# A change to a kernel

A Trainium2 kernel in raw Bass. Each change is traced through the code before it is run; then its result is given, and at the end why.

## The inputs

From the reference program:

~~~python
kernel_name = 'mk_lm_tower_d2_tok_ids2048_r4_48239a'
~~~

The reference program's inputs, by name, type and shape:

~~~text
x: int32 [8, 256]
L0_tok_Wq: float32 [4, 512, 128]
L0_tok_Wk: float32 [4, 512, 128]
L0_attn_Wr: float32 [2048, 512]
L0_attn_Wk: float32 [2048, 512]
L0_attn_Wv: float32 [2048, 512]
L0_attn_Wo: float32 [512, 2048]
L0_attn_time_decay: float32 [16, 128]
L0_attn_time_first: float32 [16, 128]
L0_attn_time_mix_k: float32 [1, 1, 512]
L0_attn_time_mix_v: float32 [1, 1, 512]
L0_attn_time_mix_r: float32 [1, 1, 512]
L0_ffn_w1: float32 [2048, 512]
L0_ffn_b1: float32 [2048]
L0_ffn_w2: float32 [512, 2048]
L0_ffn_b2: float32 [512]
L1_attn_Wq: float32 [512, 2048]
L1_attn_Wk: float32 [512, 2048]
L1_attn_Wv: float32 [512, 2048]
L1_attn_Wo: float32 [2048, 512]
L1_ffn_lut: float32 [16]
L1_ffn_gate_idx: int32 [1376, 512]
L1_ffn_up_idx: int32 [1376, 512]
L1_ffn_down_idx: int32 [512, 1376]
~~~

## The kernel

This version passes the check below. Parts that the changes do not touch are left out, as marked.

~~~python
from contextlib import ExitStack
import concourse.bass as bass
from concourse import mybir
ALU = mybir.AluOpType
ACT = mybir.ActivationFunctionType
AX = mybir.AxisListType
F32 = mybir.dt.float32
F16 = mybir.dt.float16
BF16 = mybir.dt.bfloat16
I32 = mybir.dt.int32
I16 = mybir.dt.int16
P = 128
B, S, D = 8, 256, 512
KT = D // P
NTOK = B * S
NT = NTOK // P
CH = 512
NC = NTOK // CH
TPC = CH // P
LAYERS = 4
# ... lines 21 to 43 left out
RW_UNITS = NC * R_GROUPS
RW_SLOT = [(0, 3, 1, 2)[q % 4] for q in range(RW_UNITS - R_GROUPS)] + [(0, 3, 2)[q % 3] for q in range(R_GROUPS)]
# ... lines 46 to 54 left out
def build(nc, a):
    with ExitStack() as ctx:
# ... lines 57 to 78 left out
        rinv = sb("rinv", [P, 4], F32)
        work = sb("work", [P, WORK], F32)
        ps = ctx.enter_context(nc.psum_tensor("ps", [P, 8, 512], F32))
# ... lines 82 to 96 left out
        prob = w32(1024, 768)
# ... lines 98 to 117 left out
        scored, masked, row_max, exps, inv_sum, probs = (sem(x) for x in (
            "scored", "masked", "row_max", "exps", "inv_sum", "probs"))
# ... lines 120 to 146 left out
        mv_ps, mv_hi, mv_lo, mo_ps, mo_hi, mo_lo, mw_ps, mw_acc = (sem(x) for x in (
            "mv_ps", "mv_hi", "mv_lo", "mo_ps", "mo_hi", "mo_lo", "mw_ps", "mw_acc"))
        ga_ps, up_ps, silu_sb, prod_sb, gl_hi, gl_lo = (sem(x) for x in (
            "ga_ps", "up_ps", "silu_sb", "prod_sb", "gl_hi", "gl_lo"))
        out_sem, tick = (sem(x) for x in (
            "out_sem", "tick"))
        te, ve, se, ge = nc.tensor, nc.vector, nc.scalar, nc.gpsimd
        def wait_apart(eng, which, value):
            eng.wait_ge(which, value)
            eng.sem_inc(tick, 1)
        def weight_slot(stage, g):
            if stage == "ffn":
                return wa[:, g * 4096:g * 4096 + 4096]
            b_slot = planes[:, 2:4, :].rearrange("p a b -> p (a b)")
            return b_slot if g % 2 == 0 else wa[:, :]
        def halves(slot, piece, n=PW):
            at = piece * 2 * PW
            return [slot[:, at:at + n], slot[:, at + PW:at + PW + n]]
        def pe_project(u, bank, done, w, x, between=None):
            for kt in range(KT):
                if kt == 1 and between is not None:
                    between()
                for n, (i, j) in enumerate(PASSES):
                    mm = te.matmul(ps[:, bank, :], w(i, kt), x(j, kt), start=(kt == 0 and n == 0),
                                   stop=(kt == KT - 1 and n == 2))
            mm.then_inc(done, 1)
        def pe_scores(pe, u):
            pe.wait_ge(q_split, u + 1)
            pe.wait_ge(k_split, u + 1)
            for b in range(2):
                t0 = b * S
                first = ps[:, 2, b * P:b * P + P]
                second = ps[:, 3, b * S:b * S + S]
                for n, (i, j) in enumerate(PASSES):
                    te.matmul(first, qs[i][:, t0:t0 + P], ks[j][:, t0:t0 + P], start=(n == 0), stop=(n == 2))
                for n, (i, j) in enumerate(PASSES):
                    mm = te.matmul(second, qs[i][:, t0 + P:t0 + S], ks[j][:, t0:t0 + S], start=(n == 0), stop=(n == 2))
            mm.then_inc(scored, 1)
        def pe_transpose_probs(pe, u):
            pe.wait_ge(probs, u + 1)
            for b in range(2):
                for i in range(3):
                    at = b * 384 + i * P
                    mm = te.transpose(ps[:, 4 + b, i * P:i * P + P], prob[:, at:at + P], ident[:, :])
            mm.then_inc(pT_ps, 1)
        def act_q(act, u):
            act.wait_ge(q_ps, u + 1)
            se.activation(qs[0], ps[:, 0, :], ACT.Copy, scale=SCALE).then_inc(q_hi, 1)
        def act_k(act, u):
            act.wait_ge(k_ps, u + 1)
            se.activation(ks[0], ps[:, 1, :], ACT.Copy).then_inc(k_hi, 1)
        def dve_q(dve, u):
            dve.wait_ge(q_hi, u + 1)
            ve.scalar_tensor_tensor(qs[1], ps[:, 0, :], SCALE, qs[0], ALU.mult, ALU.subtract).then_inc(q_split, 1)
        def dve_k(dve, u):
            dve.wait_ge(k_hi, u + 1)
            ve.tensor_tensor(ks[1], ps[:, 1, :], ks[0], ALU.subtract).then_inc(k_split, 1)
        def dve_max(dve, u):
            dve.wait_ge(scored, u + 1)
            mask = causal.rearrange("p (b k) -> p b k", b=1).to_broadcast([P, 2, P])
            for x in (ps[:, 2, 0:S].rearrange("p (b k) -> p b k", b=2), ps[:, 3, :].rearrange("p (b k) -> p b k", b=2)[:, :, P:S]):
                ins = ve.tensor_tensor(x, x, mask, ALU.add)
            ins.then_inc(masked, 1)
            dve.wait_ge(masked, u + 1)
            ve.tensor_reduce(nmax[:, 0:2], ps[:, 2, 0:S].rearrange("p (b k) -> p b k", b=2), AX.X, ALU.max, negate=True)
            ve.tensor_reduce(nmax[:, 2:4], ps[:, 3, :].rearrange("p (b k) -> p b k", b=2), AX.X, ALU.max, negate=True).then_inc(row_max, 1)
        def act_exp(act, u):
            act.wait_ge(row_max, u + 1)
            for b in range(2):
                x = ps[:, 2, b * P:b * P + P]
                se.activation(x, x, ACT.Exp, bias=nmax[:, b:b + 1], accum_out=rsum[:, b:b + 1])
                x = ps[:, 3, b * S:b * S + S]
                last = se.activation(x, x, ACT.Exp, bias=nmax[:, 2 + b:3 + b], accum_out=rsum[:, 2 + b:3 + b])
            last.then_inc(exps, 1)
# ... lines 221 to 233 stand in the diff
            se.activation(pT[0].rearrange("p (b k) -> p b k", b=2), pT_view, ACT.Copy).then_inc(pT_hi, 1)
        def dve_pT(dve, u):
            dve.wait_ge(pT_hi, u + 1)
            ve.tensor_tensor(pT[1].rearrange("p (b k) -> p b k", b=2), pT_view,
                             pT[0].rearrange("p (b k) -> p b k", b=2), ALU.subtract).then_inc(pT_split, 1)
        TOK = [(0, 0), (0, 1), (1, 0), (0, 2), (1, 1), (2, 0), (0, 3), (1, 2), (2, 1), (3, 0), (1, 3), (2, 2), (3, 1), (2, 3), (3, 2), (3, 3)]
        def nth(l, c, layers):
            return sum(x in layers for x, _ in TOK[:TOK.index((l, c)) + 1])
        OUT_AT = [TOK.index((LAYERS - 1, c)) + 1 for c in range(NC)]
        def outs_before(u):
            return TPC * sum(x < u for x in OUT_AT)
        LN_UNIT = OUT_AT[0] + 2
        TOK_W = wa[:, 8192:16384].rearrange("p (i l q k d) -> p i l q k d", i=2, l=LAYERS, q=2, k=KT)
        def chunk_rows(half_, c, which):
            return act_T(4 + half_)[:, which:which + 3:2, c * CH:c * CH + 384]
        def p_rows(half_, c, b):
            return act_T(4 + half_)[:, 2 * b, c * CH:c * CH + 384]
        def p_cols(half_, c, b):
            return act_T(4 + half_)[:, 2 * b + 1, c * CH:c * CH + 384]
        def ew_tile(l, half_, tt):
            at = l % 2 * 8192 + tt * 512 + half_ * 256
            return h16[:, at:at + 256]
        def ew_pair(l, half_, c, b):
            at = l % 2 * 8192 + (c * TPC + 2 * b) * 512
            return h16[:, at:at + 1024].rearrange("p (t i d) -> p t i d", t=2, i=2)[:, :, half_, :]
        h16 = h_flat.bitcast(F16)
        def tok_project0(pe, u, c, q, bank, done):
            if q == 0:
                pe.wait_ge(enc_lo, KT * (c + 1))
                pe.wait_ge(w_ready, 1)
            pe_project(u, bank, done, lambda i, kt: TOK_W[:, i, 0, q, kt, :], lambda j, kt: tokT[j][:, kt, c * CH:c * CH + CH])
        def tok_project(pe, u):
            l, c = TOK[u]
            if u > OUT_AT[0]:
                pe.wait_ge(to_free, outs_before(u - 1))
            if l == 0:
                tok_project0(pe, u, c, 0, 0, q_ps)
                tok_project0(pe, u, c, 1, 1, k_ps)
                return
            if l == 1:
                pe.wait_ge(pT_split, TOK.index((0, c)) + 1)
            else:
                pe.wait_ge(pt_lo, nth(l - 1, c, (1, 2, 3)))
            pe.wait_ge(ew_lo, 2 * nth(l - 1, c, (0, 1, 2)))
            for q, done in ((0, q_ps), (1, k_ps)):
                for b in range(2):
                    for n, (i, j) in enumerate(PASSES):
                        te.matmul(ps[:, q, b * S:b * S + S], ew_tile(l, i, c * TPC + 2 * b)[:, q * P:q * P + P],
                                  p_cols(j, c, b)[:, 0:S], start=(n == 0), stop=False)
                    for n, (i, j) in enumerate(PASSES):
                        mm = te.matmul(ps[:, q, b * S + P:b * S + S], ew_tile(l, i, c * TPC + 2 * b + 1)[:, q * P:q * P + P],
                                       p_cols(j, c, b)[:, S:384], start=False, stop=(n == 2))
                mm.then_inc(done, 1)
        def tok_ew(pe, u, b):
            l, c = TOK[u]
            k = nth(l, c, (0, 1, 2)) - 1
            if b == 0:
                pe.wait_ge(enc_lo, KT * (c + 1))
                pe.wait_ge(w_ready, l + 2)
                if outs_before(u + 1) > 0:
                    pe.wait_ge(to_free, outs_before(u + 1))
                if u > LN_UNIT:
                    pe.wait_ge(ln_done, TPC)
                if u > 0 and nth(*TOK[u - 1], (1, 2)) > 0:
                    pe.wait_ge(pr_lo, nth(*TOK[u - 1], (1, 2)))
            if k > 0:
                pe.wait_ge(ew_lo, 2 * k - 1 + b)
            for z in range(2):
                tt = c * TPC + 2 * b + z
                for kt in range(KT):
                    for n, (i, j) in enumerate(PASSES):
                        mm = te.matmul(ps[:, 6 + b, z * S:z * S + S].rearrange("p (q d) -> p q d", q=2),
                                       tokT[j][:, kt, tt * P:tt * P + P], TOK_W[:, i, l + 1, :, kt, :],
                                       start=(kt == 0 and n == 0), stop=(kt == KT - 1 and n == 2))
            mm.then_inc(ew_ps, 1)
        def tok_pt(pe, u):
# ... lines 310 to 315 left out
            for b in range(2):
                at, t0 = ps[:, 4 + b, :], b * 384
                for n, (x, y) in enumerate(PASSES):
                    te.matmul(at[:, 0:S], p_rows(x, c, b)[:, 0:P], pT[y][:, t0:t0 + S], start=(n == 0), stop=False)
                for n, (x, y) in enumerate(PASSES):
                    te.matmul(at[:, P:S], p_rows(x, c, b)[:, P:S], pT[y][:, t0 + S:t0 + 384], start=False, stop=(n == 2))
                for n, (x, y) in enumerate(PASSES):
                    mm = te.matmul(at[:, S:384], p_rows(x, c, b)[:, S:384], pT[y][:, t0 + S:t0 + 384], start=(n == 0), stop=(n == 2))
            mm.then_inc(pt_ps, 1)
        def tok_pr(pe, u):
            l, c = TOK[u]
            for b in range(2):
                pe.wait_ge(ew_lo, 2 * nth(l, c, (0, 1, 2)) - 1 + b)
                at, t0 = ps[:, 6 + b, :], b * 384
                for n, (x, y) in enumerate(PASSES):
                    te.matmul(at[:, P:384], pT[y][:, t0 + S:t0 + 384], p_rows(x, c, b)[:, P:384], start=(n == 0), stop=False)
                for n, (x, y) in enumerate(PASSES):
                    te.matmul(at[:, P:S], pT[y][:, t0 + P:t0 + S], p_rows(x, c, b)[:, 0:P], start=False, stop=(n == 2))
# ... lines 334 to 337 left out
        def tok_out(pe, c):
# ... lines 339 to 346 left out
            for n, i in enumerate(TOK_OUT):
# ... lines 348 to 351 left out
                terms = [(k0, P if late else 0)] + ([(k0 + 1, S)] if late else [])
# ... lines 353 to 384 left out
        def ln_dve_x(dve, f, c, j):
# ... lines 386 to 391 left out
            ve.tensor_scalar(ln_x(e), h[:, tt, :].rearrange("p (k t) -> p k t", k=2), mv[:, tt, 0:1], rstd[:, tt:tt + 1], ALU.subtract,
                             ALU.mult).then_inc(ln_x_ready, 1)
# ... lines 394 to 401 left out
        def ln_act(act, f, c, j):
# ... lines 403 to 406 left out
            se.activation(tokT[0][:, :, tt * P:tt * P + P], src, ACT.Copy).then_inc(ln_hi, 1)
# ... lines 408 to 476 left out
        def at_most(value, most):
            if isinstance(value, int):
                return value
            return nc.s_assert_within(value, 0, most, skip_runtime_bounds_check_because="the last pair skips the branch")
# ... lines 481 to 526 left out
        def rw_act(act, c, n):
# ... lines 528 to 531 left out
            se.activation(r_buf, ps[:, 0, :], ACT.Sigmoid).then_inc(r_sb, 1)
# ... lines 533 to 535 left out
            se.activation(k_buf, ps[:, 1, :], ACT.Copy).then_inc(k_sb, 1)
# ... lines 537 to 539 left out
            se.activation(oT[t % 4][0], o_buf, ACT.Copy).then_inc(o_hi, 1)
# ... lines 541 to 550 left out
        def rw_dve(dve, c, n):
# ... lines 552 to 554 left out
            ve.tensor_tensor(kv_buf[:, :, 1:257], k_buf.rearrange("p (b t) -> p b t", b=2),
                             ps[:, 2, :].rearrange("p (b t) -> p b t", b=2), ALU.mult).then_inc(kv_sb, 1)
# ... lines 557 to 559 left out
            w = wdec[:, n:n + 1].to_broadcast([P, S])
            for b in range(2):
                ins = ve.tensor_tensor_scan(s_buf[:, b, 1:257], w, kv_buf[:, b, 1:257], 0.0, ALU.mult, ALU.add)
# ... lines 563 to 566 left out
            ve.scalar_tensor_tensor(o_buf.rearrange("p (b t) -> p b t", b=2), kv_buf[:, :, 1:257], par[:, C_FIRST + n:C_FIRST + n + 1],
                                    s_buf[:, :, 0:256], ALU.mult, ALU.add).then_inc(s_sb, 1)
            dve.wait_ge(s_sb, t + 1)
            dve.wait_ge(r_sb, t + 1)
            ve.tensor_tensor(o_buf, o_buf, r_buf, ALU.mult).then_inc(o32_sb, 1)
# ... lines 572 to 610 left out
        def dec_block(dve, i):
# ... lines 612 to 635 left out
            for b, n in ((0, 4), (1, 2), (2, 1)):
                pairs = dec_v[:, 0:8:8 // (2 * n), :].rearrange("p (n two) c -> p n two c", two=2)
                mask = dec_m[b].rearrange("p (n c) -> p n c", n=1).to_broadcast([P, n, DEC])
# ... lines 639 to 675 left out
        def gdec_dve_pick(dve, b):
            dve.wait_ge(gdec_leaf, b + 1)
            for i, n in enumerate((4, 2, 1)):
                kept, other = gdec_pairs(b, n)
                mask = gdec_m[i].rearrange("p (n c) -> p n c", n=1).to_broadcast([P, n, DEC])
# ... lines 681 to 683 left out
        def gdec_pool_split(pool, b):
# ... lines 685 to 688 left out
            ge.tensor_scalar(hi, x, 1.0, 0.0, ALU.mult, ALU.add).then_inc(gsplit, 1)
            pool.wait_ge(gsplit, b + 1)
            ge.tensor_tensor(lo, x, hi, ALU.subtract).then_inc(gfree, 1)
        def split(pool, k, before, dst, nth, n=PW):
            wait_apart(pool, stg_full[k], 16 + before * 16)
            for x in range(0, n, CH):
                ins = ge.tensor_scalar(dst[0][:, x:x + CH], stg[:, k, x:x + CH], 1.0, 0.0, ALU.mult, ALU.add)
# ... lines 696 to 739 left out
        def ff_act(act, t):
# ... lines 741 to 745 left out
            se.activation(f32_buf[t % 2], ps[:, t % 3, :], ACT.Gelu, bias=par[:, C_B1 + t % HEADS:C_B1 + t % HEADS + 1]).then_inc(g32, 1)
# ... lines 747 to 749 left out
            se.activation(gT[t % FF_BUF][0], f32_buf[t % 2], ACT.Copy).then_inc(g_hi, 1)
# ... lines 751 to 815 left out
        def ternary(pool, k, before, which, dst, nth):
# ... lines 817 to 819 left out
            for q in parts:
                ins = ge.tensor_scalar(x[:, q], x[:, q], wsc[:, 4 + which:5 + which], magic, ALU.mult, ALU.add)
            ins.then_inc(pool_chain, 1)
            pool.wait_ge(pool_chain, nth * 2 + PC_FF + 1)
            for q in parts:
                ins = ge.tensor_scalar(x[:, q], x[:, q], -magic, 1.0, ALU.add, ALU.mult)
# ... lines 826 to 832 left out
        MU = LAYERS * NC
# ... lines 834 to 836 left out
        def mo_u(p, s, j):
            return p * 32 + MU + 4 * s + j
        def mo_q(pe, p, s, j, which, between=None):
            g, c = s // 4, s % 4
            slot = weight_slot("moba", g)
            u = mo_u(p, s, j)
# ... lines 843 to 861 left out
            pe.wait_ge(mw_acc, p * 32 + 4 * s + tt + 4)
            q = (s - 1) % 2
            pairs = [(oH[q][j][x][:, tt * P:tt * P + P], halves(prev_slot, 3)[y][:, j * D:j * D + D]) for j in range(4) for x, y in PASSES]
            for z, (x, y) in enumerate(pairs):
                mm = te.matmul(ps[:, FB, :], x, y, start=(z == 0), stop=(z == len(pairs) - 1))
            mm.then_inc(mw_ps, 1)
        TAIL_BANK = [FB, 0, 1, 2]
        def mo_out_tail(pe, tt, slot):
            n = MO_PAIRS * 32
            if tt == 0:
                pe.wait_ge(mo_lo, n)
                pe.wait_ge(mw_acc, n + 4)
            pairs = [(oH[1][j][x][:, tt * P:tt * P + P], halves(slot, 3)[y][:, j * D:j * D + D]) for j in range(4) for x, y in PASSES]
            for z, (x, y) in enumerate(pairs):
                mm = te.matmul(ps[:, TAIL_BANK[tt], :], x, y, start=(z == 0), stop=(z == len(pairs) - 1))
            mm.then_inc(mw_ps, 1)
        def mo_pv(pe, p, s, j):
            u = mo_u(p, s, j)
            pe.wait_ge(pT_split, u + 1)
            for b in range(2):
                for z, (x, y) in enumerate(PASSES):
                    te.matmul(ps[:, OB, b * S:b * S + S], vT[s % 2][x][:, 2 * b, j * P:j * P + P], pT[y][:, b * 384:b * 384 + S],
                              start=(z == 0), stop=False)
                for z, (x, y) in enumerate(PASSES):
                    mm = te.matmul(ps[:, OB, b * S + P:b * S + S], vT[s % 2][x][:, 2 * b + 1, j * P:j * P + P],
                                   pT[y][:, b * 384 + S:b * 384 + 384], start=False, stop=(z == 2))
            mm.then_inc(mo_ps, 1)
        def mo_rounds(eng, body):
            with eng.Fori(0, MO_PAIRS) as p:
                for s in range(8):
                    nstep = (p, s + 1) if s < 7 else (p + 1, 0)
                    cond = None if s < 7 else p < MO_PAIRS - 1
                    for j in range(4):
                        nround = (p, s, j + 1) if j < 3 else (*nstep, 0)
                        body(p, s, j, nround, nstep, cond if j == 3 else None, cond)
        def mo_pe(pe, p, s, j, nround, nstep, rcond, scond):
            u = mo_u(p, s, j)
            with Maybe(pe, rcond):
                mo_q(pe, *nround, 0)
            with Maybe(pe, scond):
                mo_v(pe, *nstep, j)
            if rcond is None:
                mo_q(pe, *nround, 1, lambda: pe_transpose_probs(pe, u))
            else:
                pe_transpose_probs(pe, u)
                with Maybe(pe, rcond):
                    mo_q(pe, *nround, 1)
            if s == 0 and j == 0:
                pe.wait_ge(ln_done, 48)
            mo_pv(pe, p, s, j)
            with Maybe(pe, (p > 0) if s == 0 else None):
                if s < 7:
                    pe.wait_ge(mv_lo, p * 32 + 4 * (s + 1) + j + 1)
                else:
                    with Maybe(pe, scond):
                        pe.wait_ge(mv_lo, p * 32 + 4 * (s + 1) + j + 1)
                mo_out(pe, p, s, j, weight_slot("moba", ((s - 1) % 8) // 4))
            with Maybe(pe, rcond):
                pe_scores(pe, mo_u(*nround))
        def mo_act_v(act, p, s, j):
            n = p * 32 + 4 * s + j
            act.wait_ge(mv_ps, n + 1)
            se.activation(vT[s % 2][0][:, j, :], ps[:, VB, :], ACT.Copy).then_inc(mv_hi, 1)
        def mo_act(act, p, s, j, nround, nstep, rcond, scond):
            u = mo_u(p, s, j)
            with Maybe(act, rcond):
                act_q(act, mo_u(*nround))
            with Maybe(act, scond):
                mo_act_v(act, *nstep, j)
            act_pT(act, u)
            with Maybe(act, rcond):
                act_k(act, mo_u(*nround))
            n = p * 32 + 4 * s + j
            act.wait_ge(mo_ps, n + 1)
# ... lines 936 to 941 stand in the diff
            ve.tensor_tensor(vT[s % 2][1][:, j, :], ps[:, VB, :], vT[s % 2][0][:, j, :], ALU.subtract).then_inc(mv_lo, 1)
        def mo_dve_acc(dve, p, s, tt, bank=FB):
            dve.wait_ge(mw_ps, p * 32 + 4 * s + tt + 5)
            x = h[:, ((s - 1) % 4) * TPC + tt, :]
            ve.tensor_tensor(x, ps[:, bank, :], x, ALU.add).then_inc(mw_acc, 1)
        def mo_dve(dve, p, s, j, nround, nstep, rcond, scond):
            u = mo_u(p, s, j)
            with Maybe(dve, rcond):
                dve_q(dve, mo_u(*nround))
            with Maybe(dve, scond):
                mo_dve_v(dve, *nstep, j)
            dve_pT(dve, u)
            with Maybe(dve, rcond):
                dve_k(dve, mo_u(*nround))
            n = p * 32 + 4 * s + j
            dve.wait_ge(mo_hi, n + 1)
            ve.tensor_tensor(oH[s % 2][j][1], ps[:, OB, :], oH[s % 2][j][0], ALU.subtract).then_inc(mo_lo, 1)
            with Maybe(dve, (p > 0) if s == 0 else None):
                mo_dve_acc(dve, p, s, j)
            with Maybe(dve, rcond):
                dve_max(dve, mo_u(*nround))
                dve_norm(dve, mo_u(*nround))
        GL_T = [(g, c) for g in range(3) for c in range(NC)]
        def gl_base(t):
            return sum(G_TILES[g] for g, _ in GL_T[:t])
        sg_buf = [w32(i * 512, 512) for i in range(2)]
        hT = [[[w16(1024 + ((q * 4 + m) * 2 + i) * 256, 512) for i in range(2)] for m in range(4)] for q in range(2)]
        def glu_halves(g, piece):
            if g < 2:
                return halves(weight_slot("glu", g), piece)
            if piece == 2:
                return [stg[:, 0, i * 1024:i * 1024 + 1024].bitcast(F16) for i in range(2)]
            slot = weight_slot("glu", 1 - piece)
            return [slot[:, 6 * PW + i * PW:7 * PW + i * PW] for i in range(2)]
        def gl_rows(g, m):
            return G_LAST if g == 2 and m == 2 else P
        def gl_pe_proj(pe, t):
            g, c = GL_T[t]
            if c == 0 and g < 2:
                pe.wait_ge(w_ready, WR_GL + 3 * g + 3)
            elif c == 0:
                pe.wait_ge(gfree, GDEC_BLOCKS)
            for m in range(G_TILES[g]):
                n = gl_base(t) + m
                if n >= 2:
                    pe.wait_ge(prod_sb, n - 1)
                W = G_TILES[g] * P
                for piece, done in ((0, ga_ps), (1, up_ps)):
                    bank = 2 * (n % 2) + piece
                    for kt in range(KT):
                        for z, (i, j) in enumerate(PASSES):
                            at = kt * W + m * P
                            mm = te.matmul(ps[:, bank, :], glu_halves(g, piece)[i][:, at:at + P],
                                           tokT[j][:, kt, c * CH:c * CH + CH], start=(kt == 0 and z == 0),
                                           stop=(kt == KT - 1 and z == 2))
                    mm.then_inc(done, 1)
        def gl_pe_out(pe, t):
            g, c = GL_T[t]
            pe.wait_ge(gl_lo, gl_base(t + 1))
            for j in range(TPC):
                pairs = []
                for m in range(G_TILES[g]):
                    r = gl_rows(g, m)
                    pairs += [(hT[t % 2][m][x][0:r, j * P:j * P + P], glu_halves(g, 2)[y][0:r, m * D:m * D + D]) for x, y in PASSES]
                out_tile(pe, O_GL + 4 * t + j, 6 + j % 2, pairs)
        def gl_act(act, t):
            g, c = GL_T[t]
            for m in range(G_TILES[g]):
                n = gl_base(t) + m
                act.wait_ge(ga_ps, n + 1)
                if n >= 2:
                    act.wait_ge(gl_lo, n - 1)
                se.activation(sg_buf[n % 2], ps[:, 2 * (n % 2), :], ACT.Silu).then_inc(silu_sb, 1)
                act.wait_ge(prod_sb, n + 1)
                if m == 0 and t >= 2:
                    act.wait_ge(wo_ps, O_GL + 4 * t)
                se.activation(hT[t % 2][m][0], sg_buf[n % 2], ACT.Copy).then_inc(gl_hi, 1)
        def gl_dve(dve, t, between):
            g, c = GL_T[t]
            for m in range(G_TILES[g]):
# ... lines 1022 to 1024 left out
                ve.tensor_tensor(sg_buf[n % 2], sg_buf[n % 2], ps[:, 2 * (n % 2) + 1, :], ALU.mult).then_inc(prod_sb, 1)
# ... lines 1026 to 1028 left out
        def mix_act_copy(act, f, c, j):
# ... lines 1030 to 1037 left out
            se.activation(x_buf(c)[:, :, b, at:at + P], src, ACT.Copy).then_inc(ln_done, 1)
# ... lines 1039 to 1041 left out
        def mix_dve(dve, c, kt):
# ... lines 1043 to 1052 left out
            for w in range(3):
# ... lines 1054 to 1057 left out
                ve.scalar_tensor_tensor(mix_out(e).rearrange("p (b t) -> p b t", b=2), mix_t(c, q % 2),
                                        par[:, col:col + 1], x[:, kt, :, 0:256], ALU.mult, ALU.add).then_inc(mix_y, 1)
# ... lines 1060 to 1062 left out
        def mix_act(act, c, kt):
            for e in range(12 * c + 3 * kt, 12 * c + 3 * kt + 3):
                act.wait_ge(mix_y, e + 1)
                se.activation(mix_dst(e, 0), mix_out(e), ACT.Copy).then_inc(mix_hi, 1)
        def rw_split_act(act, j):
            act.wait_ge(rw_stored[j % 2], 16 * (j // 2 + 1))
            for x in range(2):
                act.wait_ge(rw32_in[x], 16 * (j + 1))
                at = j % 2 * 2 * PW + x * RW_HALF
                se.activation(wa[:, at:at + RW_HALF], stg[:, 0, x * RW_HALF:x * RW_HALF + RW_HALF], ACT.Copy).then_inc(rw_hi, 1)
# ... lines 1073 to 1084 left out
        def tok_pe(pe):
            pe.wait_ge(w_ready, 1)
            for kt in range(KT):
                pe.wait_ge(enc_lo, kt + 1)
                for q, done in ((0, q_ps), (1, k_ps)):
                    for n, (i, j) in enumerate(PASSES):
                        mm = te.matmul(ps[:, q, :], TOK_W[:, i, 0, q, kt, :], tokT[j][:, kt, 0:CH], start=(kt == 0 and n == 0),
                                       stop=(kt == KT - 1 and n == 2))
                    if kt == KT - 1:
                        mm.then_inc(done, 1)
            pe_scores(pe, 0)
            for u, (l, c) in enumerate(TOK):
                if u == 0:
                    tok_ew(pe, 0, 0)
                    pe_transpose_probs(pe, 0)
                if u < MU - 1:
                    tok_project(pe, u + 1)
                if u in OUT_AT:
                    tok_out(pe, OUT_AT.index(u))
                if u > 0 and l < LAYERS - 1:
                    tok_ew(pe, u, 0)
                if u > 0:
                    if TOK[u - 1][0] > 0:
                        pe.wait_ge(pt_lo, nth(*TOK[u - 1], (1, 2, 3)))
                    else:
                        pe.wait_ge(pT_split, u)
                    pe_transpose_probs(pe, u)
                if u == LN_UNIT:
                    pe.wait_ge(pr_lo, nth(*TOK[u - 1], (1, 2)))
                    pe.wait_ge(ew_lo, 2 * nth(*TOK[u - 1], (0, 1, 2)))
                    ln_chunk(pe, ln_pe, 0, 0)
                if u < MU - 1:
                    pe_scores(pe, u + 1)
                if l < LAYERS - 1:
                    tok_ew(pe, u, 1)
                if l > 0:
                    tok_pt(pe, u)
                if l in (1, 2):
                    tok_pr(pe, u)
            tok_out(pe, NC - 1)
        def tok_act_out(act, c):
            for n, i in enumerate(TOK_OUT):
                act.wait_ge(to_ps, TPC * c + n + 1)
                se.activation(h[:, c * TPC + i, :], ps[:, 6 + n % 2, :], ACT.Copy).then_inc(to_free, 1)
        def tok_act_ew(act, u, b):
            l, c = TOK[u]
            act.wait_ge(ew_ps, 2 * nth(l, c, (0, 1, 2)) - 1 + b)
            se.activation(ew_pair(l + 1, 0, c, b), ps[:, 6 + b, :].rearrange("p (t d) -> p t d", t=2), ACT.Copy).then_inc(ew_hi, 1)
        def cols_act(act, ns):
            for n in ns:
                c = n // KT
                act.wait_ge(enc32, n + 1)
                se.activation(tokT[0][:, n % KT, c * CH:c * CH + CH], tok_tmp[n % 4], ACT.Copy).then_inc(enc_hi, 1)
        def tok_w_dst(i, x):
            at = 8192 + x * 4096 + i * 1024
            return wa[:, at:at + 1024]
        def tok_w_act(act, i):
            act.wait_ge(stg_full[i % 2], 16 * (i // 2 + 1))
            se.activation(tok_w_dst(i, 0), stg[:, i % 2, 0:1024], ACT.Copy).then_inc(tw_hi, 1)
        def tok_act_pT(act, u):
            l, c = TOK[u]
            if l == 0:
                act.wait_ge(probs, u + 1)
                se.activation(chunk_rows(0, c, 0), prob.rearrange("p (b k) -> p b k", b=2), ACT.Copy).then_inc(p1_hi, 1)
                act.wait_ge(pT_ps, u + 1)
                se.activation(chunk_rows(0, c, 1), pT_view, ACT.Copy).then_inc(pT_hi, 1)
                act.wait_ge(p1_lo, nth(0, c, (0,)))
            else:
                act_pT(act, u)
        def tok_act(act):
            cols_act(act, (0, 1))
            tok_w_act(act, 0)
            cols_act(act, (2, 3))
            tok_w_act(act, 1)
            cols_act(act, (4,))
            act_q(act, 0)
            act_k(act, 0)
# ... lines 1162 to 1167 stand in the diff
                    tok_act_ew(act, 0, 0)
                    tok_act_pT(act, 0)
                if u < MU - 1:
                    act_q(act, u + 1)
                    act_k(act, u + 1)
                if u in OUT_AT:
                    tok_act_out(act, OUT_AT.index(u))
                if 0 < u and l < LAYERS - 1:
                    tok_act_ew(act, u, 0)
                if 0 < u:
                    tok_act_pT(act, u)
                if u == 0:
                    tok_w_act(act, 3)
                if u == LN_UNIT:
                    ln_chunk(act, mix_act_copy, 0, 0)
                if l < LAYERS - 1:
                    tok_act_ew(act, u, 1)
                if u < MU - 1:
                    act_exp(act, u + 1)
                cols_act(act, COLS_AT.get(u, ()))
# ... lines 1188 to 1193 stand in the diff
                    col = k % 2 * 4 + k // 2
                    se.activation(stg[:, 1, :], stg[:, 1, :], ACT.Abs, accum_out=wsum[:, col:col + 1]).then_inc(abs_done, 1)
                if l > 0:
                    act.wait_ge(pt_ps, nth(l, c, (1, 2, 3)))
                    se.activation(chunk_rows(0, c, 1), pT_view, ACT.Copy).then_inc(pt_hi, 1)
                if l in (1, 2):
                    act.wait_ge(pr_ps, nth(l, c, (1, 2)))
                    se.activation(chunk_rows(0, c, 0), ps[:, 6:8, 0:384], ACT.Copy).then_inc(pr_hi, 1)
                if u in MIX_AT:
                    mix_act(act, 0, MIX_AT[u])
                rw_split_act(act, u)
            tok_act_out(act, NC - 1)
        def tok_dve_ew(dve, u, b):
            l, c = TOK[u]
            dve.wait_ge(ew_hi, 2 * nth(l, c, (0, 1, 2)) - 1 + b)
            ve.tensor_tensor(ew_pair(l + 1, 1, c, b), ps[:, 6 + b, :].rearrange("p (t d) -> p t d", t=2),
                             ew_pair(l + 1, 0, c, b), ALU.subtract).then_inc(ew_lo, 1)
        def cols_dve(dve, ns):
            def lo(n):
                c = n // KT
                dve.wait_ge(enc_hi, n + 1)
                ve.tensor_tensor(tokT[1][:, n % KT, c * CH:c * CH + CH], tok_tmp[n % 4], tokT[0][:, n % KT, c * CH:c * CH + CH],
                                 ALU.subtract).then_inc(enc_lo, 1)
            for n in ns:
                if n >= 4:
                    dve.wait_ge(enc_lo, n - 3)
                if n == 1:
                    dve.wait_ge(pet_in, 16)
                c, kt = n // KT, n % KT
                ve.scalar_tensor_tensor(tok_tmp[n % 4].rearrange("p (b t) -> p b t", b=2),
                                        tok_cols[:, c * CH:c * CH + CH].rearrange("p (b t) -> p b t", b=2), iota[:, kt:kt + 1],
                                        peT[:, kt:kt + 1, :].to_broadcast([P, 2, S]), ALU.is_equal, ALU.add).then_inc(enc32, 1)
                if n > ns[0]:
                    lo(n - 1)
            lo(ns[-1])
        def rows_dve(dve, r):
            if r < 4:
                dve.wait_ge(enc_lo, NT - 3 + r)
            else:
                dve.wait_ge(row_lo, r - 3)
            ve.scalar_tensor_tensor(tok_tmp[r % 4], row, tok_rows[:, r:r + 1], pe_rows[:, r % 2, :], ALU.is_equal, ALU.add).then_inc(row32, 1)
        def tok_dve_pT(dve, u):
            l, c = TOK[u]
            if l == 0:
                dve.wait_ge(p1_hi, nth(0, c, (0,)))
                ve.tensor_tensor(chunk_rows(1, c, 0), prob.rearrange("p (b k) -> p b k", b=2), chunk_rows(0, c, 0),
                                 ALU.subtract).then_inc(p1_lo, 1)
                dve.wait_ge(pT_hi, u + 1)
                ve.tensor_tensor(chunk_rows(1, c, 1), pT_view, chunk_rows(0, c, 1), ALU.subtract).then_inc(pT_split, 1)
            else:
                dve_pT(dve, u)
        def tok_dve(dve, chain, setup):
            cols_dve(dve, range(4))
            setup()
            cols_dve(dve, (4,))
            dve_q(dve, 0)
            dve_k(dve, 0)
            cols_dve(dve, (5, 6))
            dve_max(dve, 0)
            cols_dve(dve, (7,))
            dve_norm(dve, 0)
            for u, (l, c) in enumerate(TOK):
                if u == 0:
                    tok_dve_ew(dve, 0, 0)
                    tok_dve_pT(dve, 0)
                if u < MU - 1:
                    dve_q(dve, u + 1)
                    dve_k(dve, u + 1)
                if 0 < u and l < LAYERS - 1:
                    tok_dve_ew(dve, u, 0)
                if 0 < u:
                    tok_dve_pT(dve, u)
                if u < MU - 1:
                    dve_max(dve, u + 1)
# ... lines 1268 to 1273 left out
                if u < MU - 1:
# ... lines 1275 to 1310 left out
        def _(sp):
            sp.dma_start(tok_cols[:, 0:CH], a["tok_cols"][:, 0:CH]).then_inc(consts_in, 16)
            sp.dma_start(mask32, a["consts"][:, P:P + 132]).then_inc(consts_in, 16)
            sp.dma_start(peT[:, 0, :], a["consts"][:, K_PET:K_PET + S]).then_inc(consts_in, 16)
            sp.dma_start(peT[:, 1:KT, :].rearrange("p k t -> p (k t)"), a["consts"][:, K_PET + S:K_PET + KT * S]).then_inc(pet_in, 16)
# ... lines 1316 to 1349 left out
            def load_rw(q):
                if q < 2:
                    if q == 0:
                        sp.wait_ge(ew_ps, 2 * (MU - NC))
# ... lines 1354 to 1443 left out
                sp.dma_start(a["out"][:, c * TPC:c * TPC + TPC, :], h[:, c * TPC:c * TPC + TPC, :]).then_inc(out_sem, 16)
            sp.wait_ge(out_sem, 16 * NC)
        @block.gpsimd
        def _(pool):
            for i in range(LAYERS):
                pool.wait_ge(tw_hi, i + 1)
                for x in range(0, 1024, CH):
                    ins = ge.tensor_tensor(tok_w_dst(i, 1)[:, x:x + CH], stg[:, i % 2, x:x + CH], tok_w_dst(i, 0)[:, x:x + CH], ALU.subtract)
                ins.then_inc(w_ready, 1)
            for u in range(MU):
                for r in ROWS_AT.get(u, ()):
                    pool.wait_ge(row_hi, r + 1)
                    ge.tensor_tensor(encR(1, r), tok_tmp[r % 4], encR(0, r), ALU.subtract).then_inc(row_lo, 1)
                if u == OUT_AT[0]:
                    ln_pool_chunk(pool, 0, 0)
                rw_split_pool(pool, u)
            def ffn_piece(g, k):
                dst = weight_slot("ffn", g)[:, k * PW:k * PW + PW]
                ternary(pool, k, P_FF[k] + g, k, dst, 2 * g + k)
            def slot_free(slot):
                last = max(q for q in range(RW_UNITS) if RW_SLOT[q] == slot)
                pool.wait_ge(rw_out, RG * (last + 1))
            for c in range(1, NC):
                ln_pool_chunk(pool, 0, c)
            pool.wait_ge(scale_done, 1)
            ln_pool_chunk(pool, 1, 0)
            slot_free(1)
            ffn_piece(0, 0)
            ffn_piece(0, 1)
            ln_pool_chunk(pool, 1, 1)
            ffn_piece(1, 0)
            ln_pool_chunk(pool, 1, 2)
            ffn_piece(1, 1)
            slot_free(0)
            ffn_piece(2, 0)
            ln_pool_chunk(pool, 1, 3)
            ffn_piece(2, 1), ffn_piece(3, 0), ffn_piece(3, 1)
            def mo_w(g, pieces=range(4)):
                for k in pieces:
                    split(pool, k % 2, P_MO[k % 2] + 2 * g + k // 2, halves(weight_slot("moba", g), k), PC_MO + 4 * g + k)
            pool.wait_ge(rw_out, HEADS * NC)
            mo_w(0, (0,))
            ln_pool_chunk(pool, 2, 0)
            mo_w(0, (1, 2, 3))
            for c in range(1, NC):
                ln_pool_chunk(pool, 2, c)
            pool.wait_ge(ff_out, NF)
            mo_w(1)
            for g in (2, 3):
                pool.wait_ge(mw_ps, 8 + 16 * (g - 1))
                mo_w(g)
            def gl_w(g):
                for k in range(3):
                    i = 3 * g + k
                    n = (G_WIDTH if k < 2 else D_WIDTH)[g]
                    split(pool, i % 2, P_GL[i % 2] + i // 2, halves(weight_slot("glu", g), k, n), PC_MO + 16 + i, n)
            pool.wait_ge(mw_ps, 8 + 48)
            gl_w(0)
            for c in range(NC):
                ln_pool_chunk(pool, 3, c)
            gl_w(1)
            for b in range(GDEC_BLOCKS):
                gdec_pool_split(pool, b)
        @block.scalar
        def _(act):
            tok_act(act)
            se.activation(wtmp[:, :], par[:, C_DECAY:C_DECAY + HEADS], ACT.Exp).then_inc(act_chain, 1)
            act.wait_ge(act_chain, 1)
            se.activation(wdec[:, :], wtmp[:, :], ACT.Exp, scale=-1.0).then_inc(act_chain, 1)
            rw_act_all(act)
            ff_act_all(act)
            act.wait_ge(g_lo, NF)
            act_q(act, MU)
# ... lines 1517 to 1522 stand in the diff
            mo_rounds(act, lambda *x: mo_act(act, *x))
            ln_chunk(act, ln_act, 3, 0)
            for t in range(len(GL_T)):
                gl_act(act, t)
                if t < NC - 1:
                    ln_chunk(act, ln_act, 3, t + 1)
        @block.vector
        def _(dve):
            k = [0]
            def chain(ins):
                k[0] += 1
                ins.then_inc(dve_chain, 1)
                dve.wait_ge(dve_chain, k[0])
            ve.memset(ones, 1.0)
            ve.memset(wsum[:, :], 0.0).then_inc(wo_ps, 4)
            ve.memset(half[:, :], -0.5).then_inc(wo_acc, 2)
            ve.memset(nmax[:, :], 0.0).then_inc(rw_stored[0], 16)
            ve.memset(wsc[:, :], 0.0).then_inc(rw_stored[1], 16)
            ve.memset(rsum[:, :], 0.0).then_inc(dec_out, 16)
            ve.memset(stat[:, :, :], 0.0).then_inc(dec_chain, 1)
            ve.memset(mv[:, :, :], 0.0).then_inc(mw_ps, 8)
            ve.memset(rstd[:, :], 0.0).then_inc(mw_acc, 8)
            def setup():
                dve.wait_ge(rest_in, 96)
                lut = par[:, C_LUT:C_LUT + 16].bitcast(I32).rearrange("p (j b) -> p j b", b=2)
                ve.tensor_tensor(lutx[:, :], lut[:, :, 0], lut[:, :, 1], ALU.bitwise_xor)
                ve.tensor_copy(causal[:, :], mask32[:, 0:P])
                chain(ve.tensor_copy(tok_rows, tok_rows_i))
            dve.wait_ge(consts_in, 48)
            tok_dve(dve, chain, setup)
            dve.wait_ge(wsum_ps, 1)
            chain(ve.tensor_reduce(wsc[:, 0:2], ps[:, 7, 0:8].rearrange("p (w g) -> p w g", w=2), AX.X, ALU.add))
            chain(ve.tensor_scalar(wsc[:, 2:4], wsc[:, 0:2], 1.0 / (FF * D), 1e-8, ALU.mult, ALU.max))
            ve.reciprocal(wsc[:, 4:6], wsc[:, 2:4]).then_inc(scale_done, 1)
            dve.wait_ge(to_free, NT)
            dve.wait_ge(rw_lo, 2 * RW_PIECES)
            dve.wait_ge(abs_done, 2 * F_GROUPS)
            ve.memset(x_buf(1)[:, :, :, 0:1], 0.0).then_inc(setup_done, 1)
            for b in range(2):
                for x in (kv_buf, s_buf):
                    ins = ve.memset(x[:, b, 0:1], 0.0)
            dve.wait_ge(act_chain, 2)
            rw_dve_all(dve, chain)
            rw_dve_lo(dve, HEADS * NC - 1)
            ff_dve_all(dve, chain)
            dve_q(dve, MU)
            dve_k(dve, MU)
            ff_dve_acc(dve, NC - 1)
            mo_dve_v(dve, 0, 0, 0)
            dve_max(dve, MU)
            dve.wait_ge(ff_acc, TPC * NC)
            ln_dve_chunk(dve, 2, NC - 1, chain)
            dve_norm(dve, MU)
            for j in range(1, TPC):
                mo_dve_v(dve, 0, 0, j)
            ln_chunk(dve, ln_dve_x, 2, NC - 1)
            ln_chunk(dve, ln_dve_lo, 2, NC - 1)
            def mo_dve_round(p, s, j, *rest):
                mo_dve(dve, p, s, j, *rest)
                if s >= 5 and j == 3:
                    with last_pair(dve, p, MO_PAIRS):
                        dve.wait_ge(mw_acc, 8 + 52 + 4 * (s - 5))
                        ln_dve_chunk(dve, 3, s - 5, chain)
            mo_rounds(dve, mo_dve_round)
            ln_chunk(dve, ln_dve_x, 3, 0)
            for tt in range(TPC):
                mo_dve_acc(dve, MO_PAIRS, 0, tt, TAIL_BANK[tt])
            ln_chunk(dve, ln_dve_lo, 3, 0)
            dve.wait_ge(mw_acc, 8 + 64)
            ln_dve_chunk(dve, 3, 3, chain)
            ln_chunk(dve, ln_dve_x, 3, 1)
            def gdec_step(t, at):
                b = 3 * t - 2 + (at // 2 if at < 4 else 2) if t > 0 else 0
# ... lines 1596 to 1615 left out
        def _(pe):
# ... lines 1617 to 1625 left out
            pe_scores(pe, MU)
# ... lines 1627 to 1644 left out
def kernel(**inputs):
# ... lines 1646 to 1685 left out
    pos = np.arange(S, dtype=f)[:, None]
    div = np.exp(-(np.log(f(10000.0)) / f(D)) * np.arange(0, D, 2, dtype=f))
    enc = np.zeros((S, D), f)
# ... lines 1689 to 1691 left out
    consts = np.concatenate([
        np.eye(P, dtype=f), np.where(i[None, :] > i[:, None], f(-1e30), f(0)),
        (i[:, None] + P * np.arange(KT)[None, :]).astype(f),
        np.broadcast_to(np.arange(D, dtype=f), (P, D)), flat(rows(enc.T, S)), flat(rows(enc, D))], axis=1)
# ... lines 1696 to 1703 left out
    out = nc.dram_tensor("out", (B, S, D), F32, kind="ExternalOutput").ap()
# ... lines 1705 to 1708 left out
~~~

## The check

Each version is built for the chip and then run in the instruction-level simulator with its race detector on. The run must end, and the outputs must be finite and agree with the reference within bounds. A version can fail by a data race, a semaphore race, a deadlock, NaN or inf, wrong values, a read of memory that it has not written, or a refusal by the build. The simulator fills memory that was never written with NaN and refuses most reads of bytes that still belong to an earlier tile. The race detector takes semaphore waits and drains, with what follows from them, as order. Queue order serves between TensorE's matmuls and transposes, except in the row-tile case below; on another engine it does not order a compute instruction's write after an earlier compute instruction's read, whatever the distance. It also counts as data races, when nothing orders them, two engines on one PSUM bank and 32-partition quadrant, reads included; two matmuls from different row tiles of one tiling mode into one bank and quadrant; and two Pool instructions in which different Q7 cores both read or both write the same 16 partitions, the cores being counted from each operand's start partition. A wait on an engine's compute instruction covers its earlier compute instructions. Most reads of SBUF or PSUM bytes last written under another tensor's name are refused, padding included.

## Change 1, to the kernel above

~~~diff
--- before.py
+++ after.py
@@ -221,13 +221,12 @@
         def dve_norm(dve, u):
             dve.wait_ge(exps, u + 1)
             ve.reciprocal(rinv[:, :], rsum[:, :]).then_inc(inv_sum, 1)
-            dve.wait_ge(inv_sum, u + 1)
-            out = prob.rearrange("p (b k) -> p b k", b=2)
-            w = rinv.rearrange("p (i b) -> p i b", i=2)
-            ve.tensor_tensor(out[:, :, 0:P], ps[:, 2, 0:S].rearrange("p (b k) -> p b k", b=2),
-                             w[:, 0, :].rearrange("p (b k) -> p b k", k=1).to_broadcast([P, 2, P]), ALU.mult)
-            ve.tensor_tensor(out[:, :, P:384], ps[:, 3, :].rearrange("p (b k) -> p b k", b=2),
-                             w[:, 1, :].rearrange("p (b k) -> p b k", k=1).to_broadcast([P, 2, S]), ALU.mult).then_inc(probs, 1)
+        def act_norm(act, u):
+            act.wait_ge(inv_sum, u + 1)
+            for b in range(2):
+                se.activation(prob[:, b * 384:b * 384 + P], ps[:, 2, b * P:b * P + P], ACT.Copy, scale=rinv[:, b:b + 1])
+                last = se.activation(prob[:, b * 384 + P:b * 384 + 384], ps[:, 3, b * S:b * S + S], ACT.Copy, scale=rinv[:, 2 + b:3 + b])
+            last.then_inc(probs, 1)
         pT_view = ps[:, 4:6, 0:384]
         def act_pT(act, u):
             act.wait_ge(pT_ps, u + 1)
@@ -936,6 +935,7 @@
             se.activation(oH[s % 2][j][0], ps[:, OB, :], ACT.Copy).then_inc(mo_hi, 1)
             with Maybe(act, rcond):
                 act_exp(act, mo_u(*nround))
+                act_norm(act, mo_u(*nround))
         def mo_dve_v(dve, p, s, j):
             n = p * 32 + 4 * s + j
             dve.wait_ge(mv_hi, n + 1)
@@ -1162,6 +1162,7 @@
             cols_act(act, (5, 6))
             act_exp(act, 0)
             cols_act(act, (7,))
+            act_norm(act, 0)
             tok_w_act(act, 2)
             for u, (l, c) in enumerate(TOK):
                 if u == 0:
@@ -1188,6 +1189,8 @@
                 for r in ROWS_AT.get(u, ()):
                     act.wait_ge(row32, r + 1)
                     se.activation(encR(0, r), tok_tmp[r % 4], ACT.Copy).then_inc(row_hi, 1)
+                if u < MU - 1:
+                    act_norm(act, u + 1)
                 if u in ABS_AT:
                     k = ABS_AT.index(u)
                     act.wait_ge(stg_full[1], 16 * (LAYERS // 2 + k + 1))
@@ -1517,6 +1520,7 @@
             act_k(act, MU)
             mo_act_v(act, 0, 0, 0)
             act_exp(act, MU)
+            act_norm(act, MU)
             for j in range(1, TPC):
                 mo_act_v(act, 0, 0, j)
             ln_chunk(act, ln_act, 2, NC - 1)
~~~

### Trace

1. Hunks.
 - Hunk 1: `dve_norm` keeps `wait exps` and the reciprocal into `rinv` with `inv_sum`. The two DVE multiplies into `prob` and the DVE wait on `inv_sum` go. New `act_norm` waits `inv_sum` and runs four ScalarE Copies with `scale=rinv[...]`, from banks 2 and 3 into `prob`, the last incrementing `probs`.
 - Hunk 2: `mo_act` calls `act_norm` after `act_exp`, inside the same `Maybe(act, rcond)`.
 - Hunk 3: `tok_act` calls `act_norm(act, 0)` after `cols_act(act, (7,))`.
 - Hunk 4: in the TOK loop, `act_norm(act, u + 1)` follows the ROWS_AT copies, under `u < MU - 1`.
 - Hunk 5: `act_norm(act, MU)` follows `act_exp(act, MU)`.

2. Values. The removed code viewed `rinv` as `(i b)`, i=2: row tile 0 used columns 0 and 1, tile 1 used columns 2 and 3. `act_exp` puts its sums in `rsum[:, b]` for bank 2 and `rsum[:, 2 + b]` for bank 3. New code for b=1: `prob[:, 384:512]` from `ps[:, 2, 128:256]` with `rinv[:, 1:2]`, and `prob[:, 512:768]` from `ps[:, 3, 256:512]` with `rinv[:, 3:4]`. Widths are 128 and 256, and all 768 columns of `prob` are written. Same products, in fp32.

3. Operand legality. ScalarE may read PSUM and write SBUF. The Trainium skill's ScalarE page gives scale as an immediate or a `[128,1]` per-partition pointer; `rinv` is an SBUF fp32 `[P, 4]`, so `rinv[:, b:b+1]` fits. The skill mentions special operand handling for Copy without saying that a pointer scale is excluded, so a small doubt stays about the builder. Bias is left at its default, as in the other Copies.

4. Counts. `dve_norm` runs for u = 0, then 1..15 in the loop, then MU = 16, then once per MoBA round through `mo_u(*nround)` under `rcond`. `act_norm` runs for 0, for u+1 with u = 0..14 (1..15), for 16, and per round under the same `rcond`. The k-th call waits `inv_sum` ≥ k and lifts `probs` to k. The DVE call for 1..15 sits in lines left out (`if u < MU - 1:` is printed), but the passing code needs one such call per unit. One incrementer per semaphore; no ambiguity of increments.

5. Read after write on ScalarE. Does `act_norm(u)` see the finished exponentials and the new `rinv`? The last Exp raises `exps`; DVE waits `exps` u+1, runs the reciprocal, raises `inv_sum`; ScalarE waits it. The wait on the last Exp covers the earlier three. Both are ordered.

6. `rinv` overwritten while ScalarE still reads it? DVE's reciprocal for u+1 waits `exps` u+2, raised by `act_exp(u+1)`, which sits after `act_norm(u)` on the ScalarE queue. A wait on a compute instruction covers its engine's earlier compute instructions. For u=0: `act_norm(0)`, then in the loop `act_exp(1)`. In the rounds: `act_norm` of this round, then `act_exp` in the next. Closed. `rsum` is rewritten by `act_exp(u+1)` only after ScalarE has waited `inv_sum` u+1, so DVE's read is over. `nmax` is rewritten by `dve_max(u+1)`, after DVE waited `exps` u+1 in `dve_norm(u)`, which is kept.

7. Banks 2 and 3. Does TensorE overwrite them, or collide, before `act_norm(u)` ends? `pe_scores(u+1)` waits only on `q_split` and `k_split`. In `tok_pe`, `pe_transpose_probs(pe, u)` precedes `pe_scores(pe, u + 1)` and waits `probs` u+1, raised by the last Copy. For u=0 the transpose is in the first branch, before the scores of unit 1. In `mo_pe` both branches run the transposes before the final `pe_scores`. DVE touches the banks next after `scored` u+2. Then `act_exp(u+1)`, writing what `act_norm(u)` read on the same queue, waits `row_max`, which follows from `probs`, the transposes, `scored`. Closed.

8. `prob` as a write target on a new engine. Its readers are the PE transposes and, for l = 0, ScalarE's `chunk_rows(0, c, 0)` copy and DVE's subtraction. In the loop, `tok_act_pT(u)` comes before `act_norm(u + 1)`. For u=0: wait `pT_ps` ≥ 1 closes the transposes, and `act.wait_ge(p1_lo, nth(0, c, (0,)))` with value 1 closes DVE's read. ScalarE's own read, not ordered by its queue, is closed through `p1_hi` → DVE → `p1_lo`. For u=3, (0,2), the value is nth = 3, the third DVE subtraction: right. For u = 2, (1,0), `act_pT` waits `pT_ps` ≥ 3 and there is no DVE read. u = 14 is of the same kind. In the rounds `act_pT(act, u)` precedes the round's end. Writer to reader: all readers wait `probs` or what follows it.

9. What the old DVE `probs` covered. PE's wait on it also covered earlier DVE work, such as `dve_pT` reads of banks 4 and 5 in the rounds. Now `probs` follows from `inv_sum`, raised by DVE's reciprocal, which is later than all that work. The cover is kept transitively. The removed DVE self-wait guarded only `rinv`, which DVE no longer reads.

10. Cycle in the TOK loop? ScalarE before `act_norm(u+1)`: `act_exp(u+1)`, `cols_act`, rows. Those wait `enc32` and `row32` from DVE, neither needing `probs` u+2. After it come `abs_done`, `pt_hi`, `pr_hi`, `mix_hi`, `rw_hi`. A cycle arises only if DVE waits one of these in iteration u before its `dve_norm(u+1)`, in lines 1268 to 1273, which are left out. The printed order, `dve_max` followed six lines later by the `u < MU - 1` branch, does not show such a wait. If DVE's row or column work follows its norm, that is harmless: DVE's norm needs only `exps`. At start, DVE runs `cols_dve(7)` then `dve_norm(0)`, matching `act_exp(0)`, `cols_act(7)`, `act_norm(0)`.

11. Cycle at MU? DVE before `dve_norm(MU)`: `ff_dve_acc`, `mo_dve_v(0,0,0)` (needs `mv_hi`, from `mo_act_v(0,0,0)`, earlier on ScalarE), `dve_max`, a wait on `ff_acc`, and `ln_dve_chunk(2, ...)` given DVE's `chain`. Nothing printed there needs ScalarE's later `mo_act_v(j≥1)` or `ln_act`. `work` bytes used by the FFN stage stay ordered as before, since `inv_sum` follows the same DVE instructions.

12. Cycle in the rounds? DVE's `dve_max` and `dve_norm` end `mo_dve`, and the waits before them (`mo_hi`, `mw_ps`, `scored`) need nothing from `act_norm` of that next round. `last_pair` layer norm work follows `dve_norm`. ScalarE's next `act_q` waits `q_ps`, from PE matmuls issued before that round's transposes; PE needs `probs` only afterwards. No cycle.

13. Weighing. The riskiest new access is ScalarE's write of `prob` while DVE may still read it for layer 0; `act.wait_ge(p1_lo, ...)` in `tok_act_pT` closes it. What remains open is the unseen DVE order of step 10 and the pointer scale on Copy, neither contradicted by printed lines. The forecast is a pass.

Verdict before the run: it passes the check (chance of passing: 87 in 100).

### Result

The version passed the check. It also gave the right result on a Trainium2 chip.

## Why change 1 passed

A near version deadlocked:

~~~text
DeadlockException: Deadlock detected!
simulate(): machine quiescent with 50 timeline(s) still parked — deadlock:
  core 0 I-1167: parked on SemWait { wait: SyncWait { sync_type: semaphore, id: 144, ant_name: Some("inv_sum"), wait_mode: sem_ge_imm, wait_value: Some(1), wait_reg: None }, receive_overhead_ns: 8 }
  core 0 I-3995: parked on SemWait { wait: SyncWait { sync_type: semaphore, id: 118, ant_name: Some("enc_hi"), wait_mode: sem_ge_imm, wait_value: Some(8), wait_reg: None }, receive_overhead_ns: 7 }
[cut]
~~~

From that version to this one:

~~~diff
--- before.py
+++ after.py
@@ -1162,6 +1162,6 @@
             cols_act(act, (5, 6))
             act_exp(act, 0)
+            cols_act(act, (7,))
             act_norm(act, 0)
-            cols_act(act, (7,))
             tok_w_act(act, 2)
             for u, (l, c) in enumerate(TOK):
@@ -1186,9 +1186,10 @@
                 if u < MU - 1:
                     act_exp(act, u + 1)
-                    act_norm(act, u + 1)
                 cols_act(act, COLS_AT.get(u, ()))
                 for r in ROWS_AT.get(u, ()):
                     act.wait_ge(row32, r + 1)
                     se.activation(encR(0, r), tok_tmp[r % 4], ACT.Copy).then_inc(row_hi, 1)
+                if u < MU - 1:
+                    act_norm(act, u + 1)
                 if u in ABS_AT:
                     k = ABS_AT.index(u)
~~~

The easiest place to break is the start of the tower, where ScalarE now waits on a DVE result that it must also feed. DVE runs `cols_dve(dve, (7,))` before `dve_norm(dve, 0)`. Inside it, `lo(7)` waits `enc_hi` ≥ 8. Column 7's increment comes only from ScalarE's `cols_act(act, (7,))`, and only `dve_norm` raises `inv_sum`.

In this version `cols_act(act, (7,))` stands before `act_norm(act, 0)`, so column 7 is released first. DVE then reaches the reciprocal and `inv_sum` becomes 1.

The near version has the two calls the other way round. Its message shows both ends of that cycle: I-1167 parked on `inv_sum` ≥ 1, likely ScalarE in `act_norm(act, 0)`, and I-3995 parked on `enc_hi` ≥ 8, likely DVE in `lo(7)`. Each waits for an increment queued behind the other's wait.

The rule comes from the code and the message: two in-order queues that wait on each other must place each increment before the wait that depends on it. The original kernel was safe from this cycle because `dve_norm` made the products on DVE itself, and ScalarE never waited on `inv_sum`; its wait on `probs` stood behind `cols_act(act, (7,))`.

The new data accesses are ordered too: `probs` still gates the PE transposes, `exps` orders the next reciprocal after ScalarE's reads of `rinv`, and the `pT_ps` wait, with the `p1_lo` wait in layer 0, orders the next write of `prob`.

The trace in hindsight. The forecast was right. Step 10 decided it, with its last sentence: DVE "runs `cols_dve(7)` then `dve_norm(0)`, matching `act_exp(0)`, `cols_act(7)`, `act_norm(0)`". That is the order the near version breaks, though the step did not name the `enc_hi` wait and step 13 ranked the `prob` write as riskier.
Step 10 also says "six lines later": from the two ends of the omitted range 1268 to 1273, the branch is seven lines after `dve_max`, with six lines between.
Step 4's DVE calls for units 1 to 15 and step 10's loop argument rested on left-out lines. The pass settles in the simulator that no cycle arises there, and the build and chip run settle step 3's doubt about a pointer scale on Copy.

To carry over. When work moves from one in-order engine to another and adds a wait on the first engine, list what the first engine waits for before its increment, and check that the second engine issues those increments ahead of the new wait, in the start-up code as well as in the loop.
